# A change to a kernel

A Trainium2 kernel in raw Bass for eight cores. Each change is traced through the code before it is run; then its result is given, and at the end why.

## The inputs

From the reference program:

~~~python
kernel_name = 'mk_recurrent_d2_jaxref_1024_7e9f06'
~~~

The reference program's inputs, by name, type and shape, before any split over the cores:

~~~text
L0_attn_x: float32 [8, 4096, 1024]
L0_attn_a_param: float32 [1024]
L0_attn_w_in: float32 [8, 128, 128]
L0_attn_b_in: float32 [8, 128]
L0_attn_w_a: float32 [8, 128, 128]
L0_attn_b_a: float32 [8, 128]
L0_ffn_W1: float32 [4096, 1024]
L0_ffn_b1: float32 [4096]
L0_ffn_W2: float32 [1024, 4096]
L0_ffn_b2: float32 [1024]
L1_attn_ln_gamma: float32 [1024]
L1_attn_ln_beta: float32 [1024]
L1_attn_W_in: float32 [1024, 4232]
L1_attn_b_in: float32 [4232]
L1_attn_A_log: float32 [8]
L1_attn_D_skip: float32 [8]
L1_attn_dt_bias: float32 [8]
L1_attn_W_out: float32 [2048, 1024]
L1_attn_b_out: float32 [1024]
L1_ffn_w_gate: int32 [3072, 1024]
L1_ffn_w_up: int32 [3072, 1024]
L1_ffn_w_down: int32 [1024, 3072]
~~~

## The kernel

This version passes the check below. Parts that the changes do not touch are left out, as marked.

~~~python
import numpy as np
import concourse.bass as bass
import concourse.mybir as mybir
from concourse.bass_utils import run_bass_kernel_spmd
F32 = mybir.dt.float32
BF16 = mybir.dt.bfloat16
I32 = mybir.dt.int32
AF = mybir.ActivationFunctionType
ALU = mybir.AluOpType
AX = mybir.AxisListType
T = 4096
D = 1024
NB = 8
NC = 32
KEEP = 11264 + 192
# ... lines 16 to 18 left out
class Queue:
# ... lines 20 to 25 left out
    def due(self, toks):
        need = {}
        for sem, val in toks:
            if val > self.met.get(sem.name, 0) and val > need.get(sem.name, (None, 0))[1]:
# ... lines 30 to 33 left out
    def do(self, f, *toks, tok=True):
        self.items.append((f, self.due([t for t in toks if t is not None]), tok))
        if tok:
            self.n += 1
            return (self.sem, self.n)
        return None
    def last(self):
# ... lines 41 to 59 left out
class Prog:
    def __init__(self, nc):
# ... lines 62 to 64 left out
        self.PE = Queue(self.sem("s_pe"), False)
        self.DVE = Queue(self.sem("s_dve"), True)
        self.ACT = Queue(self.sem("s_act"), True)
        self.POOL = Queue(self.sem("s_pool"), False)
# ... lines 69 to 71 left out
    def slot(self, name):
        s = Slot(self.sem("d_" + name))
        self.slots.append(s)
        return s
    def dma(self, q, slot, out, in_, *toks):
        slot.n += 1
        sem = slot.sem
        q.do(lambda e: e.dma_start(out=out, in_=in_).then_inc(sem, 16), *toks, tok=False)
        return (sem, 16 * slot.n)
    def all_done(self):
        out = [q.last() for q in (self.PE, self.DVE, self.ACT, self.POOL)]
        return [t for t in out + [s.tok() for s in self.slots] if t is not None]
    def fence(self, queues=None):
        toks = self.all_done()
        for q in queues or (self.PE, self.DVE, self.ACT, self.POOL, self.SP):
            q.do(None, *toks, tok=False)
class Mem:
    def __init__(self, nc, at, end):
        self.nc, self.at, self.end = nc, at, end
    def get(self, name, shape, dt):
        size = int(np.prod(shape[1:])) * (2 if dt == BF16 else 4)
        at = (self.at + 31) // 32 * 32
        assert at + size <= self.end, f"{name}: {at + size - self.end} bytes too many"
        self.at = at + size
        return self.nc.alloc_sbuf_tensor_at(name, shape, dt, offset=at)
def build():
    nc = bass.Bass("TRN2", target_bir_lowering=False)
    P = Prog(nc)
    PE, DVE, ACT, POOL, SP = P.PE, P.DVE, P.ACT, P.POOL, P.SP
    def din(name, shape, dt=F32):
        return nc.dram_tensor(name, shape, dt, kind="ExternalInput").ap()
    def dmid(name, shape, dt):
        return nc.dram_tensor(name, shape, dt, kind="Internal").ap()
# ... lines 105 to 117 left out
    out = nc.dram_tensor("out", [T, D], F32, kind="ExternalOutput").ap()
    h1_d = dmid("h1", [2 * NB, 128, 32, 256], BF16)
    gt_d = dmid("gt", [NB, 8, 128, 2, 512], F32)
    x1_d = dmid("x1", [T, D], F32)
    x1T_d = dmid("x1t", [NB, 128, 8, 512], F32)
    st_d = dmid("st", [NB, 12, 128], F32)
    xn_d = dmid("xn1", [NB, 128, 8, 512], BF16)
# ... lines 125 to 132 left out
    keep = Mem(nc, base, base + KEEP)
    WB = base + KEEP
    X0 = WB + 32 * 4096
    N0 = X0 + 24 * 1024 + 32
    T0 = N0 + 16 * 1024
    S0 = T0 + 8 * 1024
    G0 = S0 + 16 * 1024
    def at(name, shape, dt, offset):
        return nc.alloc_sbuf_tensor_at(name, shape, dt, offset=offset)
    raw = [at(f"raw{k}", [128, 1024], F32, WB + 4096 * k) for k in range(32)]
    WW = at("WW", [128, 32, 2048], BF16, WB)
    WWf = at("WWf", [128, 32, 1024], F32, WB)
    Lh = [at(f"Lh{k}", [128, 1024], BF16, WB + 4096 * k) for k in range(32)]
    Hh = [at(f"Hh{k}", [128, 1024], BF16, WB + 4096 * k + 2048) for k in range(32)]
    psum = [nc.alloc_psum_tensor(f"ps{i}", [128, 512], F32) for i in range(8)]
    psbt = psum[5].bitcast(BF16)
    pf = [None] * 8
    idf = keep.get("idf", [128, 128], F32)
    idb = keep.get("idb", [128, 128], BF16)
    onesf = keep.get("onesf", [128, 128], F32)
    cons = keep.get("cons", [128, 116], F32)
    bcol, b1s, gam, bet = cons[:, 0:16], cons[:, 16:48], cons[:, 48:56], cons[:, 56:64]
    bz, dsk, cst, a_par = cons[:, 64:81], cons[:, 81:89], cons[:, 89:93], cons[:, 93:101]
    b2c = cons[:, 108:116]
    par_at = (keep.at + 31) // 32 * 32
    par = keep.get("par", [128, 64], F32)
    BCm = at("BCm", [128, 128], BF16, par_at)
    mu_all = keep.get("mu_all", [128, 32], F32)
    r_all = keep.get("r_all", [128, 32], F32)
# ... lines 162 to 180 stand in the diff
    mG = Mem(nc, G0, END)
    gw = mG.get("gw", [128, 16, 128], BF16)
    bst = mG.get("bst", [128, 4, 2, 6], F32)
    mv = mG.get("mv", [128, 4, 2], F32)
    ve = mG.get("ve", [128, 4], F32)
    rs = mG.get("rs", [128, 4], F32)
    acc = mG.get("acc", [128, 34], F32)
    thr = mG.get("thr", [128, 4], F32)
    s_c = P.slot("const")
    s_x = [P.slot(f"x{i}") for i in range(6)]
    s_w1 = [P.slot(f"w1_{i}") for i in range(32)]
    xtok = {}
    xfree = [None] * 6
    def a_load(n):
        if n < NC:
            i = n % 6
            xtok[n] = P.dma(SP, s_x[i], xt[i][:], x[n * 128:(n + 1) * 128, :], xfree[i])
    w1_tok = []
    for n in range(4):
        a_load(n)
    for k in range(32):
        fg, dc = k // 8, k % 8
        w1_tok.append(P.dma(SP, s_w1[k], raw[k][:], W1T[dc * 128:(dc + 1) * 128, fg * 1024:(fg + 1) * 1024]))
        if k == 0:
            t_c = P.dma(SP, s_c, cons[:], cons_d)
    s_gw = P.slot("gw")
    t_gw = P.dma(POOL, s_gw, gw.rearrange("p h j -> p (h j)"), gw_d)
    t = POOL.do(lambda g: g.memset(idf[:], 1.0))
    t_id = POOL.do(lambda g: g.affine_select(
        idf[:], idf[:], pattern=[[1, 128]], base=0, channel_multiplier=-1,
        compare_op=ALU.is_equal, fill=0.0), t)
    POOL.do(lambda g: g.memset(onesf[:], 1.0))
    POOL.do(lambda g: g.memset(mhalf[:], -0.5))
    t = POOL.do(lambda g: g.memset(tri[:], 1.0))
    t = POOL.do(lambda g: g.affine_select(
        tri[:], tri[:], pattern=[[1, 128]], base=0, channel_multiplier=-1,
        compare_op=ALU.is_ge, fill=0.0), t)
    t_const = POOL.do(lambda g: g.tensor_copy(idb[:], idf[:]), t_id)
# ... lines 219 to 223 left out
    def w1_sum(k):
        if k % 2:
            j = (k // 2) % 3
            t = junk_free[j] = ACT.do(lambda s: s.activation(
                hst[j].rearrange("p c f t -> p (c f t)"), raw[k][:], AF.Abs, accum_out=acc[:, k:k + 1]),
                w1_tok[k], junk_free[j])
        else:
            t = DVE.do(lambda v: v.tensor_reduce(acc[:, k:k + 1], raw[k][:], axis=AX.X, op=ALU.add,
                                                 apply_absolute_value=True), w1_tok[k])
        t_abs.append(t)
    def w_total(a0, a1, toks):
        return DVE.do(lambda v: v.tensor_reduce(acc[:, 33:34], acc[:, a0:a1], axis=AX.X, op=ALU.add), *toks)
    def w_threshold(col, bank, t):
        t = PE.do(lambda e: e.matmul(psum[bank][:, 0:1], onesf[:], acc[:, 33:34], start=True, stop=True),
                  t, t_const, pf[bank])
        t = DVE.do(lambda v: v.tensor_scalar(thr[:, col:col + 1], psum[bank][:, 0:1],
                                             0.5 / (4096 * 1024), 0.5e-8, op0=ALU.mult, op1=ALU.max), t)
# ... lines 241 to 243 left out
    def ternary(dst, src, col, *toks):
        t = DVE.do(lambda v: v.tensor_scalar(lt[:], src, thr[:, col + 1:col + 2], None, op0=ALU.is_lt),
                   lt_free[0], *toks)
        lt_free[0] = DVE.do(lambda v: v.scalar_tensor_tensor(dst, src, thr[:, col:col + 1], lt[:],
                                                             op0=ALU.is_gt, op1=ALU.subtract), t)
        return lt_free[0]
    def w1_tern(k, c0, n, H, *toks):
        src = raw[k][:, c0:c0 + n]
        t = ACT.do(lambda s: s.activation(H, src, AF.Sign, bias=thr[:, 0:1]), *toks)
        return DVE.do(lambda v: v.scalar_tensor_tensor(Lh[k][:, c0:c0 + n], src, thr[:, 0:1], H,
                                                       op0=ALU.is_gt, op1=ALU.min), t)
# ... lines 255 to 262 stand in the diff
    def a_stat(b, tt):
        n = b * 4 + tt
        i = n % 6
        for hf in range(2):
            t = DVE.do(lambda v, hf=hf: v.bn_stats(
                bst[:, tt, hf, :], xt[i][:, hf * 512:(hf + 1) * 512]), xtok[n])
        return DVE.do(lambda v: v.bn_aggr(mv[:, tt, :], bst[:, tt].rearrange("p a c -> p (a c)")), t)
    def a_rstd(t):
        t = DVE.do(lambda v: v.tensor_scalar_add(ve[:], mv[:, :, 1], EPS), t)
        return POOL.do(lambda g: g.tensor_tensor(rs[:], ve[:], mhalf[:, 0:4], op=ALU.pow), t, t_const)
    def a_apply(b, t_rs):
        for tt in range(4):
            n = b * 4 + tt
            i = n % 6
            lnx[n] = DVE.do(lambda v, tt=tt, i=i: v.tensor_scalar(
                xt[i][:], xt[i][:], mv[:, tt, 0:1], rs[:, tt:tt + 1],
                op0=ALU.subtract, op1=ALU.mult), t_rs)
    def a_trans(b, k):
        bk = 3 + k % 3
        for tt in range(4):
            n = b * 4 + tt
            t = PE.do(lambda e, tt=tt, n=n: e.transpose(
                psum[bk][:, tt * 128:(tt + 1) * 128], xt[n % 6][:, k * 128:(k + 1) * 128], idf[:]),
                pf[bk], lnx[n], t_const)
# ... lines 287 to 295 stand in the diff
                psum[6 + gi][:], gw[:, gi * 8 + k, :], xnT[b % 2][:, k, :], start=True, stop=True),
                t_gw, tr_evac[(b, k)], pf[6 + gi])
# ... lines 298 to 310 stand in the diff
    t_w1 = {}
    def a_ffn(b, ft):
        n = b * 32 + ft
        i = n % 3 if b < NB - 1 else ft % 8
        for dc in range(8):
            w = (t_w1h[(ft // 4, dc)] if ft < 8 else t_w1[(ft // 8, dc)], tr_evac[(b, dc)]) + ((pf[i],) if dc == 0 else ())
# ... lines 317 to 320 left out
        pf[i] = ACT.do(lambda s: s.activation(
            hst[j][:, :, ft % 2, :], psum[i].rearrange("p (c t) -> p c t", t=256), AF.Gelu,
            bias=b1s[:, ft:ft + 1]), t, hst_free[j])
        if ft % 2:
            f0 = ft - 1
            hst_free[j] = P.dma(SP, s_h[j], h1_d[b * 2:(b + 1) * 2, :, f0:f0 + 2, :].rearrange("c p f t -> p c (f t)"),
                                hst[j].rearrange("p c f t -> p c (f t)"), pf[i])
        if ft == 31:
            xnT_free[b % 2] = t
            h1st[b] = list(hst_free)
        if b == NB - 1 and ft in (7, 15):
            h1_free[ft // 8] = t
    s_w2 = [P.slot(f"w2{i}") for i in range(2)]
# ... lines 334 to 338 left out
    def a_w2load(n):
        if n < 64:
            f = n % 32
            w2_tok[n] = P.dma(POOL, s_w2[n % 2], wst[n % 2][:], W2T[f * 128:(f + 1) * 128, :], *w2free[n % 2])
    def a_w2():
# ... lines 344 to 353 left out
        if n < 32:
            t = DVE.do(lambda v: v.tensor_reduce(
                acc[:, f:f + 1], wst[i][:], axis=AX.X, op=ALU.add, apply_absolute_value=True), td)
# ... lines 357 to 370 left out
    t = ACT.do(lambda s: s.activation(pc(1), pc(1), AF.Exp, scale=-1.0), t)
    t = ACT.do(lambda s: s.activation(pc(1), pc(1), AF.Ln, bias=1.0), t)
    tA = ACT.do(lambda s: s.activation(cst[:, 3:4], cst[:, 2:3], AF.Exp))
    t = DVE.do(lambda v: v.scalar_tensor_tensor(pc(2), a_par, 0.0, pc(1), op0=ALU.max, op1=ALU.add), t)
    t = DVE.do(lambda v: v.tensor_scalar_add(pc(2), pc(2), 1e-3), t)
    DVE.do(lambda v: v.tensor_scalar_mul(pc(3), pc(2), -0.5), t)
    DVE.do(lambda v: v.tensor_scalar_mul(pc(4), pc(2), -1.0), t)
    t = DVE.do(lambda v: v.reciprocal(pc(7), pc(2)), t)
    DVE.do(lambda v: v.tensor_scalar(pc(5), pc(7), -2.0 * L1M, -1.0, op0=ALU.mult, op1=ALU.add), t)
    DVE.do(lambda v: v.tensor_scalar_mul(pc(6), pc(7), -2.0 * LN7), t)
# ... lines 381 to 388 stand in the diff
        if k == 5:
            t_rs = a_rstd(t_st)
        w1_sum(k)
        if k == 7:
            a_apply(0, t_rs)
            a_trans(0, 0)
        if k > 7 and k % 3 == 2:
            j = (k - 8) // 3
            if j < 7:
# ... lines 398 to 404 stand in the diff
    sgn = [at(f"sgn{i}", [128, 1024], BF16, S0 + 6144 + 2048 * i) for i in range(3)]
    sgn_free = [None] * 3
    t_w1h = {}
    for h in range(2):
        for dc in range(8):
            j = dc % 3
# ... lines 411 to 417 left out
    sv = [at("sv0", [128, 8, 512], F32, X0), at("sv1", [128, 8, 512], F32, S0)]
    gv = [at(f"gv{i}", [128, 512], F32, X0 + 16384 + 2048 * i) for i in range(2)]
    cl = [at("cl0", [128, 514], F32, X0 + 20480), at("cl1", [128, 514], F32, G0 + 2176)]
    rd = at("rd", [128, 512], F32, X0 + 22560)
    h1s = [WW[:, 8 * i:8 * i + 8, 0:1024] for i in range(2)]
    xr = [at(f"xr{i}", [128, 512], F32, T0 + 2048 * i) for i in range(3)]
    rd3 = at("rd3", [128, 512], F32, T0 + 6144)
    mG = Mem(nc, G0, END)
    wtl = mG.get("wtl", [128, 8, 136], BF16)
    gv += [at(f"gv{i}", [128, 512], F32, WB + 4096 * (26 + i)) for i in (2, 3)]
    rdl = [rd] + [at(f"rd{i}", [128, 512], F32, WB + 4096 * (29 + i)) for i in (1, 2)] + [rd3]
    s_gv = [P.slot(f"gv{i}") for i in range(4)]
    s_sv = [[P.slot(f"sv{i}_{j}") for j in range(2)] for i in range(2)]
# ... lines 431 to 433 left out
    rec_tok, scar_tok = {}, {}
# ... lines 435 to 441 left out
    def b_gvload(n):
        if n < NB * 8:
            i = gvi(n)
            gv_tok[n] = P.dma(SP, s_gv[i], gv[i][:], gt_d[n // 8, n % 8, :, 0, :], *gv_free[i], gt_tok[divmod(n, 8)])
    def b_svload(n):
        if n < NB * 8:
            b, k = divmod(n, 8)
            sv_tok[n] = P.dma(SP, s_sv[b % 2][k % 2], sv[b % 2][:, k, :], gt_d[b, k, :, 1, :],
                              *sv_free[b % 2][k // 4], *((sv_tok[n - 2],) if k > 1 else ()))
    rex = {}
    car_tok = [None] * 8
    scar = at("scar", [128, 8], F32, sst_at + 896)
    def b_recI(n):
        if n < NB * 8:
            ci_tok[n] = POOL.do(lambda g: g.tensor_copy(cl[n % 2][:, 0:2], car[:, n % 8, :]),
                                *cl_free[n % 2], car_tok[n % 8])
    def b_recA(n):
        b, k = divmod(n, 8)
        G, r, i, L = gv[gvi(n)], rdl[rdi(n)], rdi(n), cl[n % 2]
        lim = bass.AP(par[:].tensor, 48 + k, [[64, 128], [0, 512]])
        tc = DVE.do(lambda v: v.tensor_tensor_scan(
            L[:, 2:514], G[:], lim, L[:, 1:2], op0=ALU.add, op1=ALU.min), gv_tok[n], ci_tok[n])
        td = DVE.do(lambda v: v.tensor_sub(r[:], L[:, 1:513], L[:, 0:512]), tc, rd_free[i])
        car_tok[k] = POOL.do(lambda g: g.tensor_copy(car[:, k, :], L[:, 512:514]), tc)
        cl_free[n % 2] = (td, car_tok[k])
        ta = ACT.do(lambda s: s.activation(G[:], G[:], AF.Exp, scale=par[:, 32 + k:33 + k]), tc)
        tr = ACT.do(lambda s: s.activation(r[:], r[:], AF.Exp, scale=par[:, 24 + k:25 + k]), td)
        rex[n] = (ta, tr)
    def b_recM(n):
        G = gv[gvi(n)]
        ta, tr = rex[n]
        ta = ACT.do(lambda s: s.activation(G[:], G[:], AF.Ln, scale=-0.25, bias=zq[:, 1:2]), ta, t_q)
        ta = ACT.do(lambda s: s.activation(G[:], G[:], AF.Exp, scale=0.5), ta)
        rex[n] = (ta, tr)
    def b_recC(n):
        b, k = divmod(n, 8)
        G, r, i = gv[gvi(n)], rdl[rdi(n)], rdi(n)
        S = sv[b % 2][:, k, :]
        ta, tr = rex[n]
        tm = DVE.do(lambda v: v.tensor_mul(S, S, G[:]), ta, sv_tok[n])
        gv_free[gvi(n)] = (tm,)
        tm = DVE.do(lambda v: v.tensor_scalar_add(S, S, 1e-7), tm)
# ... lines 484 to 490 stand in the diff
    s_xo = [P.slot(f"xo{i}") for i in range(3)]
    xr_free = [None] * 3
    xr_tok = {}
    xo_tok = {}
    def b_load(n):
        if n < 2 * NB:
            h1_tok[n] = P.dma(SP, s_h1[n % 2], h1s[n % 2], h1_d[n].rearrange("p (a f) t -> p a (f t)", a=8),
                              h1_free[n % 2], *h1st[n // 2])
    def b_xload(g):
        if g < 2 * NC:
            xr_tok[g] = P.dma(SP, s_xr[g % 3], xr[g % 3][:], xT_d[g // 4, g % 4], xr_free[g % 3])
    def b_early(q):
        if q == 0:
            free = tuple(xfree)
            gv_free[0] = gv_free[1] = sv_free[0][0] = sv_free[0][1] = free
            rd_free[0] = xfree[(NB * 4 - 1) % 6]
            cl_free[0] = free
            cl_free[1] = (gate_tok[0],)
            rd_free[3] = thx_free[1]
            xr_free[0] = xr_free[1] = thx_free[0]
            xr_free[2] = thx_free[1]
# ... lines 512 to 533 left out
    for b in range(NB):
        nxt = b + 1 < NB
        for q in range(16):
# ... lines 537 to 543 left out
            if nxt:
# ... lines 545 to 556 left out
                if q in (3, 5, 14, 15):
                    a_load((b + 2) * 4 + (3, 5, 14, 15).index(q))
# ... lines 559 to 564 left out
    assert w2["n"] == 64
    endA = (PE.last(), DVE.last())
# ... lines 567 to 576 left out
    wn = [at(f"wn{i}", [128, 1024], BF16, N0 + 2048 * i) for i in range(8)]
    s_wr = [P.slot("winx"), P.slot("winz")]
    win_todo = [(dc, q) for q in (4, 3, 2) for dc in range(8)] + [(dc, 0) for dc in range(4)]
    win_todo += [(dc, 1) for dc in range(8)] + [(dc, 0) for dc in range(4, 8)]
    def b_winload(*toks):
        dc, q = win_todo.pop(0)
        c0 = q * 1024
        n = 136 if q == 4 else 1024
        win["t"] = P.dma(POOL, s_wr[q < 2], winp(dc, c0, n), Win[dc * 128:(dc + 1) * 128, c0:c0 + n], *endA, *toks)
        return win["t"]
    win = {}
    dn_tok = {}
    def b_down(g):
        hb, p = divmod(g, 4)
        bk = g % 6
        H = h1s[hb % 2].rearrange("p a (f t) -> p a f t", t=256)
        for e in range(2):
            fb = 2 * p + e
            for f in range(32):
                t = PE.do(lambda q, f=f, fb=fb, e=e: q.matmul(
                    psum[bk][:, e * 256:(e + 1) * 256], Hh[f][:, fb * 128:(fb + 1) * 128], H[:, f // 4, f % 4, :],
                    start=(f == 0), stop=(f == 31)),
                    h1_tok[hb], pf[bk], t_w2[f], tok=(f == 31 and e == 1))
        if p == 3:
            h1_free[hb % 2] = t
        dn_tok[g] = t
    def b_silu(g):
        p = g % 4
        bk = g % 6
        for e in range(2):
            sl = slice(e * 256, (e + 1) * 256)
            pf[bk] = ACT.do(lambda s, e=e, sl=sl: s.activation(
                psum[bk][:, sl], psum[bk][:, sl], AF.Silu, bias=b2c[:, 2 * p + e:2 * p + e + 1]), dn_tok[g])
    def b_tail(g):
        hb, p = divmod(g, 4)
        b, half = divmod(hb, 2)
        bk = g % 6
        S = sv[b % 2][:, 2 * p:2 * p + 2, half * 256:(half + 1) * 256]
        n = b * 8 + 2 * p
        tm = pf[bk] = DVE.do(lambda v: v.tensor_mul(S, S, psum[bk].rearrange("p (e t) -> p e t", e=2)),
                             pf[bk], rec_tok[n], rec_tok[n + 1], scar_tok[n], scar_tok[n + 1])
        X = xr[g % 3].rearrange("p (e t) -> p e t", e=2)
        ta = DVE.do(lambda v: v.tensor_add(X, X, S), tm, xr_tok[g])
        if half and p % 2:
# ... lines 621 to 627 stand in the diff
    zst = [at(f"zst{i}", [128, 4, 2, 128], BF16, T0 + 2048 * i) for i in range(2)]
    xst = [at(f"xst{i}", [128, 512], BF16, T0 + 4096 + 1024 * i) for i in range(2)]
    dts = at("dts", [128, 512], F32, S0)[64:72, :]
    Bf = at("Bf", [64, T], BF16, S0)
    CC = at("CC", [128, T], BF16, S0 + 8192)
    mG = Mem(nc, G0 + 2176, END)
# ... lines 634 to 640 stand in the diff
    def uTk(b, k):
# ... lines 642 to 676 stand in the diff
                                                 xq[i][:, c * 128:(c + 1) * 128], idf[:]),
                      xq_tok[j], pf[bk], tok=(c == 3))
        for c in range(4):
            td = DVE.do(lambda v, c=c: v.bn_stats(sst[:, c, k, :], psum[bk][:, c * 128:(c + 1) * 128]), t, st_prev[0])
        sst_tok[b] = td
        t = pf[bk] = ACT.do(lambda s: s.activation(xq[i][:], psum[bk][:], AF.Copy), td)
# ... lines 683 to 689 stand in the diff
        sl = slice(b * 4, (b + 1) * 4)
        t0 = DVE.do(lambda v: v.tensor_copy(st12[:, 0, :], smv[:, :, 0]), t)
        DVE.do(lambda v: v.tensor_copy(mu_all[:, sl], smv[:, :, 0]))
        DVE.do(lambda v: v.tensor_scalar_add(ssm[:, 0, :], smv[:, :, 1], EPS))
        t = DVE.do(lambda v: v.tensor_scalar(ssm[:, 1, :], smv[:, :, 1], 1.0 + EPS, EPS * EPS,
# ... lines 695 to 712 stand in the diff
        tu = DVE.do(lambda v: v.tensor_mul(U, X[:], rows[:, 2, :]), *uT_free[b % 2])
        xq_free[i] = (tu,)
        if k == 7:
            row_free[0] = (tu,)
        uT_tok[b] = ACT.do(lambda s: s.activation(U, U, AF.Identity, scale=gam[:, k:k + 1], bias=bet[:, k:k + 1]), tu)
        t = P.dma(POOL, s_xb[k % 2], xn_d[b, :, k, :], xb[k % 2][:], tx)
        xb_free[k % 2] = (t,)
        if k > 5:
            xn_tok[b] = xb_free[0] + xb_free[1]
# ... lines 722 to 725 left out
    s_bx = P.slot("bx")
# ... lines 727 to 732 left out
    for i in range(NC):
        m = 2 * i + 8
        last = i - (NC - 4)
# ... lines 736 to 738 left out
        if m + 2 < NB * 8:
# ... lines 740 to 750 left out
        if m < NB * 8:
# ... lines 752 to 755 left out
            for n in (m + 2, m + 3):
                b_svload(n)
        if i:
            b_xload(2 * i + 1)
            b_xload(2 * i + 2)
        if last == 0:
# ... lines 762 to 794 stand in the diff
    for e in range(2):
        b_silu(2 * NC - 2 + e)
    for e in range(2):
        b_tail(2 * NC - 2 + e)
    while win_todo:
        b_winload(PE.last())
    t_win = win["t"]
# ... lines 802 to 809 stand in the diff
        return tiles[3 * dc + c // 1024][:, c % 1024:c % 1024 + 128]
    gu_todo = [(half, dc, i) for half in range(2) for dc in range(8) for i in range(4)]
    s_gu = [P.slot("gu0"), P.slot("gu1")]
    t_gu = [None, None]
    def gu_load(*toks):
        half, dc, i = gu_todo.pop(0)
        src, c0, n, tile, d0 = ((wgT, 0, 1024, 0, 0), (wgT, 1024, 512, 1, 0),
                                (wuT, 0, 512, 1, 512), (wuT, 512, 1024, 2, 0))[i]
        t_gu[half] = P.dma(POOL, s_gu[half], (Hh, Lh)[half][3 * dc + tile][:, d0:d0 + n],
                           src[dc * 128:(dc + 1) * 128, half * 1536 + c0:half * 1536 + c0 + n], *toks)
# ... lines 820 to 824 left out
    s_z = [P.slot(f"z{i}") for i in range(2)]
    xst_free = [endB, endB]
    s_xs = [P.slot(f"xs{i}") for i in range(2)]
    dts_free = [endB]
    s_dt = P.slot("dt")
    dt_tok, bc_tok, btk_tok, z_tok, xs_tok = {}, {}, {}, {}, {}
    def c_small(b):
# ... lines 832 to 837 left out
        dt_tok[b] = P.dma(SP, s_dt, dt_d[b * 4:(b + 1) * 4].rearrange("c h t -> h c t"),
# ... lines 839 to 845 left out
        sl = slice(b * 512, (b + 1) * 512)
        ACT.do(lambda s: s.activation(Bf[:, sl], psum[i2][0:64, :], AF.Identity, bias=bz[0:64, 16:17]), t, *endB)
        ACT.do(lambda s: s.activation(CC[0:64, sl], psum[i2][64:128, :], AF.Identity, bias=bz[64:128, 16:17]))
        bc_tok[b] = pf[i2] = ACT.do(lambda s: s.activation(CC[64:128, sl], psum[i2][64:128, :], AF.Identity,
                                                           bias=bz[64:128, 16:17]))
# ... lines 851 to 856 left out
        pf[5] = btk_tok[b] = DVE.do(lambda v: v.tensor_copy(
            Btok[:, b * 4:(b + 1) * 4, :].rearrange("p c n -> p (c n)"), psbt[:, 0:256]), t)
    def c_z(b, ft):
# ... lines 860 to 866 left out
        pf[i] = ACT.do(lambda s: s.activation(
            zst[j][:, :, ft % 2, :], psum[i].rearrange("p (c t) -> p c t", t=128), AF.Silu,
            bias=bz[:, ft:ft + 1]), t, *z_free[j])
        if ft % 2:
            t = P.dma(SP, s_z[j], z_d[b * 4:(b + 1) * 4, :, ft - 1:ft + 1, :].rearrange("c p f t -> p c (f t)"),
# ... lines 872 to 877 left out
    def c_xs(b, tt, fb):
# ... lines 879 to 885 left out
        pf[i] = DVE.do(lambda v: v.tensor_add(xst[j][:], psum[i][:], WWf[:, 28 + fb, 0:512]),
                       t, *xst_free[j], t_bx)
        t = P.dma(SP, s_xs[j], xs_d[b * 4 + tt, :, fb * 512:(fb + 1) * 512], xst[j][:], pf[i])
# ... lines 889 to 892 left out
    def c_mid(g, bank):
        c0 = g * 16
        sl = P.slot(f"mid{g}")
        t = P.dma(SP, sl, R[0][:], dt_d[c0:c0 + 16].rearrange("c h t -> (c h) t"),
# ... lines 897 to 899 left out
        t1 = ACT.do(lambda s: s.activation(R[1][:], R[0][:], AF.Abs), t)
        t1 = ACT.do(lambda s: s.activation(R[1][:], R[1][:], AF.Exp, scale=-1.0), t1)
        t1 = ACT.do(lambda s: s.activation(R[1][:], R[1][:], AF.Ln, bias=1.0), t1)
        yield
        t = DVE.do(lambda v: v.scalar_tensor_tensor(R[0][:], R[0][:], 0.0, R[1][:], op0=ALU.max, op1=ALU.add), t1)
        t1 = DVE.do(lambda v: v.tensor_scalar(R[1][:], R[0][:], cst[:, 3:4], None, op0=ALU.mult), t, t_nA)
        zer = bass.AP(zq[:].tensor, 0, [[2, 128], [0, 128]])
        tL = DVE.do(lambda v: v.tensor_tensor_scan(R[2][:], R[1][:], zer, 0.0, op0=ALU.add, op1=ALU.add), t1)
        t_mid[("L", g)] = P.dma(SP, sl, L_d[c0:c0 + 16].rearrange("c h t -> (c h) t"), R[2][:], tL)
# ... lines 909 to 912 left out
        tw = ACT.do(lambda s: s.activation(R[1][:], R[0][:], AF.Exp, scale=-1.0, bias=R[2][:, 127:128]), tp)
        yield
        i = bank()
        PE.do(lambda e: e.transpose(psum[i][:, 0:128], R[0][:], idf[:]), tp, pf[i])
        PE.do(lambda e: e.transpose(psum[i][:, 128:256], R[1][:], idf[:]), tw)
        te = PE.do(lambda e: e.transpose(psum[i][0:1, 256:384], R[2][:, 127:128], idf[:]))
# ... lines 919 to 931 left out
    xg = [at("xg0", [128, 8, 512], BF16, X0), at("xg1", [128, 8, 512], BF16, N0)]
    Lb = [at("Lb0", [128, 8, 128], F32, X0 + 8192), at("Lb1", [128, 8, 128], F32, N0 + 8192)]
    xsc = [at("xsc0", [128, 2048], BF16, X0 + 12288), at("xsc1", [128, 2048], BF16, N0 + 12288)]
    zc = [at("zc0", [128, 16, 128], BF16, X0 + 16384), at("zc1", [128, 16, 128], BF16, T0)]
    yst = [at("yst0", [128, 16, 128], BF16, X0 + 20480), at("yst1", [128, 16, 128], BF16, T0 + 4096)]
    def hi(k):
        return WB + 4096 * k + 2048
    def lo(k):
        return WB + 4096 * k
# ... lines 941 to 952 left out
    s_sc = [[P.slot(f"sc{i}_{j}") for j in range(3)] for i in range(2)]
    sc_tok = {}
    sc_free = [[()] * 3 for _ in range(2)]
    def d_load(c):
# ... lines 957 to 959 left out
        sc_tok[c] = (
            P.dma(SP, s_sc[i][0], Lb[i][:], bass.AP(L_d.tensor, c * 1024, [[0, 128], [1, 1024]]).rearrange(
                "p (h t) -> p h t", t=128), *sc_free[i][0], t_mid[("L", c // 16)]),
            P.dma(SP, s_sc[i][1], xsc[i][:], xs_d[c], *sc_free[i][1], *xs_tok[c]),
            P.dma(SP, s_sc[i][2], zc[i][:], z_d[c], *sc_free[i][2], *z_tok[c // 4]))
# ... lines 965 to 983 left out
    def d_prep(c):
        i = c % 2
        g, cc = c // 16, c % 16
        sl = slice(c * 128, (c + 1) * 128)
        t = PE.do(lambda e: e.matmul(psum[7][:, 0:128], Bf[:, sl], CC[0:64, sl], start=True, stop=True), pf[7])
        t = pf[7] = DVE.do(lambda v: v.tensor_mul(BCm[:], psum[7][:, 0:128], tri[:]), t)
        bcb = bass.AP(BCm[:].tensor, 0, [[128, 128], [0, 8], [1, 128]])
        t = mx_free[i] = DVE.do(lambda v: v.tensor_mul(sct[:], Mx[i][:], bcb), t, mx_tok[c], sct_free[0])
        t1 = DVE.do(lambda v: v.tensor_add(sct[:], sct[:], DI[:]), t)
        for e in range(2):
            ccb = bass.AP(CC[:].tensor, 64 * e * T + c * 128, [[T, 64], [0, 4], [1, 128]])
            t2 = el_free[0] = DVE.do(lambda v, e=e, ccb=ccb: v.tensor_mul(
                Cx[64 * e:64 * e + 64, :, e, :], eL[64 * e:64 * e + 64], ccb), el_tok[c], cx_free[0], t_st0)
        btb = bass.AP(Btok[:].tensor, c * 64, [[NC * 64, 128], [0, 8], [1, 64]])
        wtb = bass.AP(wsT[g][:].tensor, cc * 8, [[128, 128], [1, 8], [0, 64]])
        t3 = DVE.do(lambda v: v.tensor_mul(Bw[:], btb, wtb), bw_free[0], btk_tok[c // 4])
        ready[c] = (t1, t2, t3)
# ... lines 1001 to 1003 left out
    s_y = [P.slot(f"y{i}") for i in range(2)]
    yt, y_tok = {}, {}
    def d_ypair(c, j):
        i = c % 2
        bk = 4 + j % 2
        X = xsc[i]
        for hf in range(2):
            PE.do(lambda q, hf=hf: q.matmul(
                psum[bk][:, hf * 256:(hf + 1) * 256], stb[:, j * 256 + hf * 128:j * 256 + (hf + 1) * 128],
                Cx[:, j].rearrange("p e t -> p (e t)"), start=True, stop=False),
                ready[c][1], stb_tok[0], pf[bk], tok=False)
            for e in range(2):
                h = 2 * j + e
                t = PE.do(lambda q, h=h, hf=hf, e=e: q.matmul(
                    psum[bk][:, hf * 256 + e * 128:hf * 256 + (e + 1) * 128],
# ... lines 1019 to 1022 left out
        pf[bk] = DVE.do(lambda v: v.tensor_mul(
            by_head(yst[i]), psum[bk].rearrange("p (f e t) -> p f e t", f=2, e=2), by_head(zc[i])),
            t, sc_tok[c][2], *yst_free[i])
        yt[c] = t
        if j == 3:
            cx_free[0] = sct_free[0] = t
            sc_free[i][2] = (pf[bk],)
            y_tok[c] = P.dma(POOL, s_y[i], y_d[c], yst[i][:], pf[bk])
            yst_free[i] = (y_tok[c],)
    def d_state(c, q):
# ... lines 1033 to 1040 left out
        for j in (2 * q, 2 * q + 1):
            S = stf[q][:, (j % 2) * 256:(j % 2 + 1) * 256]
            pf[6] = DVE.do(lambda v, j=j, S=S: v.scalar_tensor_tensor(
                S, S, decS[:, c, j:j + 1], psum[6][:, (j % 2) * 256:(j % 2 + 1) * 256],
                op0=ALU.mult, op1=ALU.add), t, t_mid[c // 16])
# ... lines 1046 to 1050 left out
    s_xg = [P.slot(f"xg{i}") for i in range(2)]
    xg_tok, xg_free = {}, [(), ()]
    def g_load(n):
        if n < 2 * NB:
            b = n % NB
            xg_tok[n] = P.dma(SP, s_xg[n % 2], xg[n % 2].rearrange("p k t -> p (k t)"),
                              xn_d[b].rearrange("p k t -> p (k t)"), *xg_free[n % 2], *xn_tok[b])
# ... lines 1058 to 1073 stand in the diff
            if q < 16:
                c_xs(b, q // 4, q % 4)
            else:
                c_z(b, q - 16)
            if q == 1:
                c_btok(b)
            if b == NB - 1:
                if q == 0:
                    free = row_free[0] + xb_free[0] + xb_free[1] + uT_free[0]
                    xg_free[0] = free
                    sc_free[0] = [free] * 3
# ... lines 1085 to 1090 stand in the diff
                    d_prep(0)
            if b == 4 and q % 5 == 2 and q < 30:
                if q == 2:
                    mid = c_mid(0, c_bank)
                next(mid)
    assert gu_todo[0][0] == 1
    endC = (PE.last(), DVE.last(), ACT.last()) + z_tok[NB - 1] + xs_tok[NC - 1]
    xg_free[1] = (PE.last(),)
    sc_free[1] = [endC] * 3
    yst_free[1] = endC
    s_wd = P.slot("wd")
    s_wo = P.slot("wo")
    wd = Hh[0:24]
    wo = [Lh[k] for k in (28, 29, 30, 31)]
    wo.append(at("wo_g", [128, 1024], BF16, G0))
    wo.append(at("wo_x", [128, 1024], BF16, X0 + 6144))
# ... lines 1107 to 1111 left out
    s_hg = [P.slot(f"hg{i}") for i in range(3)]
    hg_tok = {}
    gcnt = [0]
    def g_ft(p, b, ft):
        n = p * NB + b
# ... lines 1117 to 1124 left out
        pf[i] = ts = ACT.do(lambda s: s.activation(sg[i][:], psum[i][:], AF.Silu, scale=1.0 / 127.0),
# ... lines 1126 to 1132 left out
        if ft % 2:
            f0 = p * 12 + ft - 1
            t2 = P.dma(POOL, s_hg[j], hg_d[b * 4:(b + 1) * 4, :, f0:f0 + 2, :].rearrange("c p f t -> p c (f t)"),
                       hgs[j].rearrange("p c f t -> p c (f t)"), pf[2 + i])
            hgs_free[j] = (t2,)
# ... lines 1138 to 1140 left out
    hl = [at(f"hl{i}", [128, 24, 128], BF16, o) for i, o in enumerate((X0, X0 + 8192, N0 + 8192))]
    yl = [at(f"yl{i}", [128, 16, 128], BF16, o) for i, o in enumerate((X0 + 16384, X0 + 20480, T0))]
    xl = [at(f"xl{i}", [128, 1024], F32, o) for i, o in enumerate((S0, S0 + 4096, T0 + 4096))]
    bo = at("bo", [128, 1024], F32, S0 + 8192)
    sx = [at(f"sx{i}", [128, 512], F32, S0 + 12288 + 2048 * i) for i in range(2)]
    gx = [at(f"gx{i}", [128, 512], F32, N0 + 2048 * i) for i in range(2)]
    s_e = [[P.slot(f"e{i}_{j}") for j in range(4)] for i in range(3)]
    e_tok = {}
    e_free = [[()] * 3 for _ in range(3)]
    def e_loady(n):
        e_tok[(0, n)] = P.dma(SP, s_e[n % 3][0], yl[n % 3][:], y_d[n], *e_free[n % 3][0], y_tok[n])
    def e_loadh(n):
        e_tok[(1, n)] = P.dma(SP, s_e[n % 3][1], hl[n % 3][:], hg_d[n], *e_free[n % 3][1],
                              *hg_tok[n // 4], *hg_tok[NB + n // 4])
    def e_loadx(n):
        e_tok[(2, n)] = P.dma(SP, s_e[n % 3][2], xl[n % 3][:], x1_d[n * 128:(n + 1) * 128, :], *e_free[n % 3][2],
                              *x1_tok[n // 4])
    def wo_load(*toks):
        f = wo_todo.pop(0)
        wot["t"] = P.dma(POOL, s_wo, wo[f][:], Wo[f * 128:(f + 1) * 128, :], *toks)
    wot = {}
    d_load(1)
    for n in range(2 * NB):
        p, b = n // NB, n % NB
        g_load(n + 1)
        if n == 2 * NB - 1:
            e_free[0][1] = xg_free[0]
            e_loadh(0)
        for q in range(2):
# ... lines 1170 to 1192 left out
            if n < 4:
                for _ in range(4):
                    gu_load(*endC[:1])
            elif n < 7 and len(wo_todo) > 11:
                wo_load(endC[0], endC[1])
            elif NB <= n < NB + 4:
                for _ in range(3):
                    fd = wd_todo.pop(0)
                    t_wd = P.dma(POOL, s_wd, wd[fd][:], wdT[fd * 128:(fd + 1) * 128, :], *endP)
            if c == NC - 2:
# ... lines 1203 to 1209 left out
                s_bo = P.slot("bo")
                t_bo = P.dma(SP, s_bo, bo[:], bass.AP(bo_r.tensor, 0, [[0, 128], [1, 1024]]), *e_free[0][2])
# ... lines 1212 to 1215 left out
        if n == NB - 1:
            endP = (PE.last(),)
    while wo_todo:
        wo_load(PE.last())
# ... lines 1220 to 1233 left out
    def e_down(n, hf):
# ... lines 1235 to 1237 left out
        sl = slice(hf * 512, (hf + 1) * 512)
        for f in range(24):
            td = PE.do(lambda e, f=f: e.matmul(psum[bd][:], hl[i][:, f, :], wd[f][:, sl],
# ... lines 1241 to 1245 left out
    def e_out(n, hf):
# ... lines 1247 to 1249 left out
        sl = slice(hf * 512, (hf + 1) * 512)
        for f in range(16):
            to = PE.do(lambda e, f=f: e.matmul(psum[bo_][:], yl[i][:, f, :], wo[f][:, sl],
# ... lines 1253 to 1257 left out
        X = xl[i][:, sl]
        t = DVE.do(lambda v: v.tensor_scalar(sx[k][:], X, mu_all[:, n:n + 1], r_all[:, n:n + 1],
                                             op0=ALU.subtract, op1=ALU.mult), e_tok[(2, n)], *sx_free[k])
        t = DVE.do(lambda v: v.tensor_add(sx[k][:], sx[k][:], bo[:, sl]), t, t_bo)
        t = pf[bo_] = DVE.do(lambda v: v.tensor_add(sx[k][:], sx[k][:], psum[bo_][:]), t, to)
        tg = pf[bd] = ACT.do(lambda s: s.activation(gx[k][:], psum[bd][:], AF.Silu,
                                                    scale=1.0 / (127.0 * 127.0)), ed_tok[g], *gx_free[k])
# ... lines 1265 to 1283 left out
    with nc.Block() as block:
        @block.gpsimd
        def _(e):
            POOL.play(e)
        @block.sync
        def _(e):
            SP.play(e)
        @block.tensor
        def _(e):
            PE.play(e)
        @block.vector
        def _(e):
            DVE.play(e)
        @block.scalar
        def _(e):
# ... lines 1299 to 1332 left out
~~~

## The check

Each version is built for the chip and then run in the instruction-level simulator with its race detector on. The run must end, and the outputs must be finite and agree with the reference within bounds. A version can fail by a data race, a semaphore race, a deadlock, NaN or inf, wrong values, a read of memory that it has not written, or a refusal by the build. The simulator fills memory that was never written with NaN and refuses most reads of bytes that still belong to an earlier tile.

## Change 1, to the kernel above

~~~diff
--- before.py
+++ after.py
@@ -162,19 +162,23 @@
     mhalf = keep.get("mhalf", [128, 8], F32)
     zq = keep.get("zq", [128, 2], F32)
     car = keep.get("car", [128, 8, 2], F32)
+    btok_at = (keep.at + 31) // 32 * 32
     Btok = keep.get("Btok", [128, NC, 64], BF16)
+    ws_at = (keep.at + 31) // 32 * 32
     wsT, LpT, sst_at = [], [], 0
     for i in range(2):
         sst_at = (keep.at + 31) // 32 * 32
         wsT.append(keep.get(f"wsT{i}", [128, 128], F32))
         LpT.append(keep.get(f"LpT{i}", [128, 128], F32))
     decS = keep.get("decS", [128, NC, 4], F32)
+    di_at = (keep.at + 31) // 32 * 32
     DI = keep.get("DI", [128, 8, 128], BF16)
     tri = keep.get("tri", [128, 128], BF16)
     xt = [at(f"xt{i}", [128, 1024], F32, X0 + 4096 * i) for i in range(6)]
     xnT = [at(f"xnT{i}", [128, 8, 512], BF16, N0 + 8192 * i) for i in range(2)]
-    thx = [at(f"thx{i}", [128, 2, 512], F32, o)
-           for i, o in enumerate((T0, T0 + 4096, X0 + 16384, X0 + 20480))]
+    thx = [at(f"thx{i}", [128, 2, 512], F32, T0 + 4096 * i) for i in range(2)]
+    thx0 = [at(f"thx0_{i}", [128, 2, 512], F32, o) for i, o in enumerate((
+        X0 + 16384, X0 + 20480, N0 + 8192, N0 + 12288, btok_at, ws_at))] + thx
     hst = [at(f"hst{i}", [128, 2, 2, 256], BF16, S0 + 2048 * i) for i in range(3)]
     wst = [at(f"wst{i}", [128, 1024], F32, S0 + 6144 + 4096 * i) for i in range(2)]
     lt = at("lt", [128, 1024], BF16, S0 + 14336)
@@ -255,8 +259,8 @@
     lnx = {}
     xnT_free = [None, None]
     tr_evac = {}
-    thx_free = [None] * 4
-    s_gt = [P.slot(f"gt{i}") for i in range(4)]
+    thx_free = [None] * 2
+    s_gt = [P.slot(f"gt{i}") for i in range(8)]
     gate_tok = {}
     gt_tok = {}
     h1st = {}
@@ -287,9 +291,10 @@
             if k == 7:
                 xfree[n % 6] = t
         tr_evac[(b, k)] = ACT.do(lambda s: s.activation(xnT[b % 2][:, k, :], psum[bk][:], AF.Copy),
-                                 t, xnT_free[b % 2])
+                                 t, xnT_free[b % 2], *(xn1_free if b == 1 else ()))
     def a_gates(b, k):
-        j = k % 2 if b else k % 4
+        j = k % 2
+        G, fr = (thx[j], thx_free[j]) if b else (thx0[k], None)
         bk = 3 + k % 3
         for gi in (1, 0):
             gate_tok[gi] = PE.do(lambda e, gi=gi: e.matmul(
@@ -298,13 +303,17 @@
         th = {}
         for gi in (1, 0):
             th[gi] = pf[6 + gi] = ACT.do(lambda s, gi=gi: s.activation(
-                thx[j][:, 1 - gi, :], psum[6 + gi][:], AF.Tanh, scale=0.5,
-                bias=bcol[:, 8 * gi + k:8 * gi + k + 1]), gate_tok[gi], thx_free[j], t_par)
-        t1 = DVE.do(lambda v: v.tensor_scalar(thx[j][:, 0, :], thx[j][:, 0, :],
+                G[:, 1 - gi, :], psum[6 + gi][:], AF.Tanh, scale=0.5,
+                bias=bcol[:, 8 * gi + k:8 * gi + k + 1]), gate_tok[gi], fr, t_par)
+        t1 = DVE.do(lambda v: v.tensor_scalar(G[:, 0, :], G[:, 0, :],
                                               par[:, 40 + k:41 + k], 1.0, op0=ALU.max, op1=ALU.add), th[1], t_par)
         t2 = pf[bk] = DVE.do(lambda v: v.scalar_tensor_tensor(
-            thx[j][:, 1, :], thx[j][:, 1, :], 1.0, psum[bk][:], op0=ALU.add, op1=ALU.mult), th[0])
-        thx_free[j] = gt_tok[(b, k)] = P.dma(POOL, s_gt[j], gt_d[b, k], thx[j][:], t1, t2)
+            G[:, 1, :], G[:, 1, :], 1.0, psum[bk][:], op0=ALU.add, op1=ALU.mult), th[0])
+        if b:
+            thx_free[j] = gt_tok[(b, k)] = P.dma(POOL, s_gt[j], gt_d[b, k], G[:], t1, t2)
+        else:
+            gt0[k] = (t1, t2)
+    gt0 = {}
     h1_free = [None, None]
     hst_free = [None] * 3
     s_h = [P.slot(f"h{i}") for i in range(3)]
@@ -381,8 +390,6 @@
     t_nA = DVE.do(lambda v: v.tensor_scalar_mul(cst[:, 3:4], cst[:, 3:4], -1.0), tA)
     t_bdt = DVE.do(lambda v: v.tensor_add(cst[:, 0:1], cst[:, 0:1], cst[:, 1:2]))
     t_par = DVE.do(lambda v: v.tensor_scalar_mul(bcol, bcol, 0.5))
-    for h in range(8):
-        DVE.do(lambda v, h=h: v.tensor_scalar_mul(DI[:, h, :], idf[:], dsk[:, h:h + 1]), t_const)
     for k in range(2, 32):
         if k < 6:
             t_st = a_stat(0, k - 2)
@@ -398,7 +405,11 @@
                 a_trans(0, j + 1)
             a_gates(0, j)
     hst_free = list(junk_free)
-    xfree[4], xfree[5] = thx_free[2:]
+    for k in range(8):
+        gt_tok[(0, k)] = P.dma(POOL, s_gt[(k + 2) % 8], gt_d[0, k], thx0[k][:], *gt0[k], w1_tok[31])
+    xfree[4], xfree[5] = gt_tok[(0, 0)], gt_tok[(0, 1)]
+    xn1_free = (gt_tok[(0, 2)], gt_tok[(0, 3)])
+    thx_free = [gt_tok[(0, 6)], gt_tok[(0, 7)]]
     for n in range(4, 8):
         a_load(n)
     t_thr1 = w_threshold(0, 7, w_total(0, 32, t_abs))
@@ -484,7 +495,8 @@
         init = 0.0 if b == 0 else scar[:, k:k + 1]
         rec_tok[n] = rd_free[i] = DVE.do(lambda v: v.tensor_tensor_scan(
             S, r[:], S, init, op0=ALU.mult, op1=ALU.add), tm, tr, scar_tok.get(n - 8))
-        scar_tok[n] = POOL.do(lambda g: g.tensor_copy(scar[:, k:k + 1], S[:, 511:512]), rec_tok[n])
+        scar_tok[n] = POOL.do(lambda g: g.tensor_copy(scar[:, k:k + 1], S[:, 511:512]), rec_tok[n],
+                              gt_tok[(0, 5)])
     s_h1 = [P.slot(f"h1l{i}") for i in range(2)]
     h1_tok = {}
     s_xr = [P.slot(f"xr{i}") for i in range(3)]
@@ -621,7 +633,8 @@
             sv_free[b % 2][p // 2] = (ta,)
         xr_free[g % 3] = xo_tok[g] = P.dma(POOL, s_xo[g % 3], x1T_d[b, :, 2 * p:2 * p + 2, half * 256:(half + 1) * 256],
                                            X, ta)
-    xq = [at(f"xq{i}", [128, 512], F32, o) for i, o in enumerate((X0, X0 + 2048, X0 + 4096, X0 + 6144, T0 + 6144))]
+    xq = [at(f"xq{i}", [128, 512], F32, o) for i, o in enumerate(
+        (X0, X0 + 2048, X0 + 4096, X0 + 6144, T0 + 6144, *(WB + 4096 * k for k in range(24, 28))))]
     rows = at("rows", [128, 3, 512], F32, X0 + 8192)
     xb = [at(f"xb{i}", [128, 512], BF16, X0 + 14336 + 1024 * i) for i in range(2)]
     uT0 = at("uT0", [128, 8, 512], BF16, X0 + 16384)
@@ -634,7 +647,7 @@
     R = [mG.get(f"R{i}", [128, 128], F32) for i in range(3)]
     Bw = mG.get("Bw", [128, 8, 64], BF16)
     sst = at("sst", [128, 4, 8, 6], F32, sst_at)
-    srow = at("srow", [12, 128], F32, G0 + 2176 + 1536)
+    srow = at("srow", [12, 128], F32, di_at)
     smv = at("smv", [128, 4, 2], F32, sst_at + 768)
     ssm = at("ssm", [128, 2, 4], F32, sst_at + 800)
     st12 = at("st12", [128, 3, 4], F32, sst_at + 832)
@@ -642,35 +655,40 @@
         if b % 2 == 0:
             return uT0[:, k, :]
         return Lh[8 + k // 2][:, (k % 2) * 512:(k % 2) * 512 + 512]
-    s_xq = [P.slot(f"xq{i}") for i in range(5)]
-    s_xw = [P.slot(f"xw{i}") for i in range(5)]
+    lnq = [("s", b, k, 5 + (b * 8 + k) % 4) for b in range(2) for k in range(8)]
+    lnq += [("a", 0, k, k % 4) for k in range(8)]
+    for b in range(NB):
+        if b + 2 < NB:
+            lnq += [("s", b + 2, k) for k in range(8)]
+        if b + 1 < NB:
+            lnq += [("a", b + 1, k) for k in range(8)]
+    lnq = [e if len(e) == 4 else e + ((n - 24) % 5,) for n, e in enumerate(lnq)]
+    s_xq = [P.slot(f"xq{i}") for i in range(9)]
+    s_xw = [P.slot(f"xw{i}") for i in range(9)]
     s_xb = [P.slot(f"xb{i}") for i in range(2)]
     s_row = [P.slot("row0"), P.slot("row1")]
-    xq_free = [()] * 5
+    xq_free = [()] * 9
     xq_tok = {}
     xq_n = [0, 0]
-    x1_tok, xn_tok, row_tok = {}, {}, {}
+    x1_tok, xn_tok, row_tok, st_tok = {}, {}, {}, {}
     row_free, st_prev = [()], [None]
     xb_free = [(), ()]
     sst_tok = {}
     uT_tok = {}
     uT_free = [(), ()]
-    def xqi(j):
-        return j % 4 if j < 16 else j % 5
     def c_load():
         j = xq_n[0]
-        if j >= 16 * NB:
+        if j >= len(lnq):
             return
         xq_n[0] += 1
-        b, k = j // 16, j % 8
-        i = xqi(j)
+        _, b, k, i = lnq[j]
         xq_tok[j] = P.dma(POOL, s_xq[i], xq[i][:], x1T_d[b, :, k, :], *xq_free[i],
                           *(xo_tok[b * 8 + h * 4 + k // 2] for h in range(2)))
-    def c_stat(b, k):
+    def c_stat():
         j = xq_n[1]
         xq_n[1] += 1
-        assert j % 16 == k and j // 16 == b
-        i = xqi(j)
+        kind, b, k, i = lnq[j]
+        assert kind == "s"
         bk = 6 + k % 2
         for c in range(4):
             t = PE.do(lambda e, c=c: e.transpose(psum[bk][:, c * 128:(c + 1) * 128],
@@ -683,7 +701,7 @@
         xq_free[i] = (P.dma(POOL, s_xw[i], x1_d[b * 512:(b + 1) * 512, k * 128:(k + 1) * 128].rearrange(
             "(c p) f -> p c f", p=128), xq[i].rearrange("p (c f) -> p c f", f=128), t),)
         x1_tok[b] = x1_tok.get(b, ()) + xq_free[i]
-    def c_rows(b, *toks):
+    def c_rowa(b):
         for c in range(4):
             t = DVE.do(lambda v, c=c: v.bn_aggr(smv[:, c, :], sst[:, c].rearrange("p a c -> p (a c)")), sst_tok[b])
         st_prev[0] = t
@@ -695,18 +713,23 @@
                                              op0=ALU.mult, op1=ALU.add))
         t = POOL.do(lambda g: g.tensor_tensor(st12[:, 1:3, :].rearrange("p a c -> p (a c)"),
                                               ssm.rearrange("p a c -> p (a c)"), mhalf[:], op=ALU.pow), t)
+        return t0, t
+    def c_rowb(b, t0, t):
+        sl = slice(b * 4, (b + 1) * 4)
         DVE.do(lambda v: v.tensor_copy(r_all[:, sl], st12[:, 1, :]), t)
         t = PE.do(lambda e: e.transpose(psum[7][0:12, 0:128], st12.rearrange("p a c -> p (a c)"), idf[:]),
                   t, t0, pf[7])
-        t = pf[7] = DVE.do(lambda v: v.tensor_copy(srow[:], psum[7][0:12, 0:128]), t, row_tok.get(b - 1), *toks)
-        t = P.dma(POOL, s_row[0], st_d[b], srow[:], t)
+        t = pf[7] = DVE.do(lambda v: v.tensor_copy(srow[:], psum[7][0:12, 0:128]), t, st_tok.get(b - 1),
+                           gt_tok[(0, 5)])
+        st_tok[b] = P.dma(POOL, s_row[0], st_d[b], srow[:], t)
+    def c_rowl(b):
         row_tok[b] = P.dma(POOL, s_row[1], rows.rearrange("p a t -> p (a t)"),
-                           bass.AP(st_d.tensor, b * 1536, [[0, 128], [1, 1536]]), t, *row_free[0])
-    def c_app(b, k):
+                           bass.AP(st_d.tensor, b * 1536, [[0, 128], [1, 1536]]), st_tok[b], *row_free[0])
+    def c_app():
         j = xq_n[1]
         xq_n[1] += 1
-        assert j % 16 == 8 + k and j // 16 == b
-        i = xqi(j)
+        kind, b, k, i = lnq[j]
+        assert kind == "a"
         X, U = xq[i], uTk(b, k)
         t = DVE.do(lambda v: v.tensor_sub(X[:], X[:], rows[:, 0, :]), xq_tok[j], row_tok[b])
         tx = DVE.do(lambda v: v.tensor_mul(xb[k % 2][:], X[:], rows[:, 1, :]), t, *xb_free[k % 2])
@@ -762,33 +785,33 @@
             free = sv_free[0][0] + sv_free[0][1] + (rec_tok[NB * 8 - 1],)
             xq_free[0:4] = [free] * 4
             row_free[0] = xb_free[0] = xb_free[1] = uT_free[0] = free
+            c_rowl(0)
             for _ in range(4):
                 c_load()
             t_bx = P.dma(SP, s_bx, WWf[:, 28:32, 0:512], bass.AP(binx.tensor, 0, [[0, 128], [512, 4], [1, 512]]),
                          rec_tok[NB * 8 - 1])
-        for e in range(2):
-            b_down(2 * i + e)
-            if last == 0 and e == 1:
-                for k in range(4):
-                    c_stat(0, k)
-                for k in range(4):
-                    c_load()
-            if last == 1 and e == 1:
-                for k in range(4, 8):
-                    c_stat(0, k)
-            if last == 2 and e == 0:
-                c_rows(0, scar_tok[NB * 8 - 1], car_tok[7])
-                for k in range(4):
-                    c_load()
-            if last == 3:
-                for k in range(4 * e, 4 * e + 4):
-                    c_app(0, k)
-                    if e == 0:
-                        c_load()
-        if last < 0 and len(win_todo) > 12:
+        if 6 <= i < 9:
+            c_load()
+        b_down(2 * i)
+        if i in (17, 25):
+            ln_t = c_rowa((i - 17) // 8)
+        if 9 <= i < 25:
+            c_stat()
+            if i < 22:
+                c_load()
+        if i in (18, 26):
+            c_rowb((i - 18) // 8, *ln_t)
+        if last > 0:
+            for _ in range((3, 3, 2)[last - 1]):
+                c_app()
+                c_load()
+        b_down(2 * i + 1)
+        if last < 0 and len(win_todo) > 16:
             t = b_winload()
             if len(win_todo) == 16:
                 t_winx = t
+        elif i >= 26 and len(win_todo) > 12:
+            b_winload(*(xq_free[5] + xq_free[6] + xq_free[7] + xq_free[8]))
         if last >= 2:
             for _ in range(4):
                 b_winload(dn_tok[2 * (NC - 2) - 1])
@@ -802,8 +825,7 @@
     endB = (PE.last(), DVE.last(), ACT.last()) + tuple(xr_free)
     xq_free[4] = endB
     uT_free[1] = endB
-    for _ in range(5):
-        c_load()
+    c_rowl(1)
     def gu(half, which, dc, ft):
         c = which * 1536 + ft * 128
         tiles = (Hh, Lh)[half]
@@ -1058,16 +1080,19 @@
     for b in range(NB):
         c_small(b)
         for q in range(32):
-            if b + 1 < NB:
-                if q in (0, 1, 2, 3, 4, 9, 10, 11):
-                    c_stat(b + 1, (0, 1, 2, 3, 4, 9, 10, 11).index(q))
-                if q in (5, 6, 7, 8, 9, 13, 14, 15):
-                    c_load()
-                if q == 12:
-                    c_rows(b + 1)
-                if q in (20, 21, 23, 24, 26, 27, 29, 30):
-                    c_app(b + 1, (20, 21, 23, 24, 26, 27, 29, 30).index(q))
-                    c_load()
+            if q % 2 == 0 and (b + 2 < NB if q < 16 else b + 1 < NB):
+                if q < 16:
+                    c_stat()
+                else:
+                    c_app()
+                c_load()
+            if b + 2 < NB:
+                if q == 18:
+                    ln_t = c_rowa(b + 2)
+                if q == 22:
+                    c_rowb(b + 2, *ln_t)
+                if q == 31:
+                    c_rowl(b + 2)
             if b < 2 and q % 2 == 0 or b == 0 and q < 16:
                 if gu_todo and gu_todo[0][0] == 0:
                     gu_load(endB[0])
@@ -1085,6 +1110,10 @@
                     yst_free[0] = free
                     d_load(0)
                     g_load(0)
+                if q == 4:
+                    for h in range(8):
+                        t_di = DVE.do(lambda v, h=h: v.tensor_scalar_mul(DI[:, h, :], idf[:], dsk[:, h:h + 1]),
+                                      t_const, st_tok[NB - 1])
                 if q == 8:
                     d_decay(0)
                 if q == 16:
~~~

### Trace

1. The diff by hunk.
- Adds `btok_at`, `ws_at`, `di_at`. `thx` shrinks to two tiles and `thx0` gives block 0 eight.
- `s_gt` grows to 8 slots, `thx_free` shrinks to 2.
- `tr_evac` takes `xn1_free` at b = 1. `a_gates` picks its tile by b and defers block 0's stores through `gt0`.
- The DI build leaves the prologue. Block 0's stores come after the W1 loop, behind `w1_tok[31]`.
- `scar` copies and `srow` wait for `gt_tok[(0, 5)]`. `srow` moves to `di_at`.
- `xq` gets tiles 5 to 8 at `WB + 4096 * 24..27`, and the list `lnq` drives loads, stats and applies.
- `c_rows` splits into `c_rowa`, `c_rowb`, `c_rowl`. Phase B runs stats for blocks 0 and 1, and phase C runs two blocks ahead.
- Win loads change pace. DI is built at b = 7, q = 4.

2. Tile sizes of `thx0`. Each tile is 2·512·4 = 4096 bytes. Btok is 32·64·2 = 4096, an exact fit. From `ws_at`: four [128,128] F32 tiles take 2048, decS 512, DI 2048, so 4608 in all. Tile 5 ends 512 bytes before `tri`, which POOL filled at the start. Tiles 0 and 1 are xt[4] and xt[5], tiles 2 and 3 are xnT[1], tiles 6 and 7 are `thx`. Nothing shares bytes with another tile of block 0.

3. Who reuses those bytes?
- Loads 0 to 3 use only xt[0..3]. Loads 4 and 5 wait on `xfree[4], xfree[5]`, which are stores 0 and 1.
- The first xnT[1] write is at b = 1 and waits on `xn1_free`, stores 2 and 3. The name is evaluated only when b == 1, after its assignment.
- Gates at (1, 0) and (1, 1) wait on stores 6 and 7, and slots (6+2)%8 = 0 and 1 match `s_gt[j]`. No two DMAs are in flight on one of these semaphores.
- Btok is written in phase C, after `b_gvload(4)` took `gt_tok[(0, 4)]` and its consumers ran.

4. Are all eight `gt0` entries made? k = 8, 11, ..., 29 gives j = 0..7. `w1_tok[31]` comes from SP DMAs issued without a wait on these stores, so the POOL wait closes no cycle.

5. Tile 5 against scar, sst and srow. `sst_at` is ws_at + 1024 and scar lies at +1920. The scar copy carries `gt_tok[(0, 5)]`. The sst writes (+1024 to +1792) name no such token. Could they overtake the store? The stat consumes `xq_tok`, whose load waits on `xo_tok`, from `ta`, from `tm`, which waits on `scar_tok[n]`, itself behind the store. That chain orders it. scar (+896 to +928 from `sst_at`) is disjoint from sst, smv, ssm and st12 (end +880), so stats may run while the recurrence lives.

6. `srow` and DI. `srow` no longer overlaps cl[1], so early row work is safe from the recurrence. DI is rewritten after `st_tok[NB - 1]`, set at b = 5, q = 22, so the key exists. `t_di` is never passed on. Is the later DI read ordered? `d_prep` adds DI after `t`, a DVE token issued later than all eight DI writes. Reaching that count needs their increments too, so the same-engine read is covered.

7. Loads and stats in phase B. `lnq` entries 0..15 are stats with tiles 5..8. Loads at i = 6, 7, 8 give j = 0..2, and i = 9..21 give 13 more, up to j = 15. Stats at i = 9..24 are 16. At i = 9 stat 0 is followed by load 3 (tile 8). At i = 10 stat 1 is followed by load 4 into tile 5, already released by stat 0's store. Load 8 at i = 14 needs xo_tok 8 and 12. The silu and tail calls inside the loop are left out, but the closing pair after the loop handles 2·NC−2 and 2·NC−1, so the lag is about one iteration.

8. Are the bytes of tiles 5 to 8 free? The printed phase B users of the low halves, the Win loads aside, are h1s at rows 0..15, gv2 and gv3 at 28 and 29, rd1 and rd2 at 30 and 31, and the binx load (`t_bx`) at 28..31. Old W1 weights in rows 24..27 were last read by PE in phase A; `xo_tok` descends from a phase B matmul, and the Trainium skill's page TensorE: Matmul & The Clock Gate states that matmuls start and complete in program order. `winp` is left out. Win loads go 40 to 16 over i = 0..23. At i = 26..29 four more wait on `xq_free[5..8]`, final since stat 15 at i = 24. Counts then run 12, 8, 4, as before. `t_winx` is still set at 16.

9. Aggregation. i = 17 calls `c_rowa(0)` before stat 8 overwrites sst, and that stat waits `st_prev[0]`. i = 25 does block 1 after its last stat at 24. `c_rowb(0)` at i = 18 uses bank 7 after stat 9, also bank 7, waiting `pf[7]`. `b_down` uses banks g % 6, so 6 and 7 are separate.

10. Applies for block 0. At i = 28 `row_free[0]` is set, then `c_rowl(0)` and loads 16..19 go to tiles 0..3. Applies number 3+3+2 = 8, with loads 20..27. Load 24 takes (24−24)%5 = 0, released by apply 20. Load 28 (tile 4) occurs in phase C with `xq_free[4] = endB`.

11. A removed wait: old `c_rows` took `scar_tok[63]` and `car_tok[7]`. Does that expose cl[0] under uT0? POOL's last car copy from cl[0] (n = 62) reads X0+22528..22536, which is uT0 slice k = 6. That apply falls at i = 31. The tail of g = 59 waits on `scar_tok[62]` and `scar_tok[63]`, later POOL counts than the car copy, and with the lag of step 7 it runs on DVE before this. Slices 0..5 miss those bytes, while `free` includes `rec_tok[63]` for gv and the remaining cl reads. The suspicion closes, resting on the lag of the left-out tail calls.

12. Phase C. q = 0, 2, ..., 14 are stats of b+2 and q = 16..30 applies of b+1, the order of `lnq`. For b = 6 only applies run; for b = 7 neither. The asserts hold, with loads four ahead over five tiles. Rows for b+2 load at q = 31, after apply k = 7 at q = 30 set `row_free`. `c_rowl(1)` runs between phases with `st_tok[1]` from i = 26. Between `c_rowa` at q = 18 and `c_rowb` at q = 22 nothing writes st12 except POOL's own pow, which is awaited. x1_d stores on `s_xw` never double up, since each tile's next load awaits its store.

13. Semaphores grow by 12. All waits name tokens made earlier in program order, so the POOL queue cannot close a cycle.

14. Weighing. The riskiest access is the uT0 slice over cl[0] after the dropped wait, closed by `scar_tok[n + 1]` in `b_tail`. Next is xq over rows 24..27, closed by the `xo_tok` waits and the `xq_free[5]`..`[8]` waits of the late Win loads. No fault is found; the forecast is a pass, with residual doubt over the unseen `winp`.

Verdict before the run: it passes the check (chance of passing: 83 in 100).

### Result

The version passed the check. It also gave the right result on a Trainium2 chip.

## Why change 1 passed

A near version failed with a data race:

~~~text
RaceCondition: Single-core race (core 0)
READ(sst_241) without proper synchronization with prior op WRITE(sst_241) which is DVE instruction #766, but this READ is only synchronized with DVE instructions through #764.
Prior Instruction I-22213 : DVE BNStats wait:S[s_pe]>=686 out=[dt.float32@sst_241_set:[[192, 128], [1, 6]]] in=[dt.float32@ps6_set:[[512, 128], [1, 128]]]  update:S[s_dve]++1
Current Instruction I-22217 : DVE BNStatsAggregate out=[dt.float32@smv_243_set:[[8, 128], [1, 2]]] in=[dt.float32@sst_241_set:[[192, 128], [1, 48]]]  update:S[s_dve]++1
~~~

From that version to this one:

~~~diff
--- before.py
+++ after.py
@@ -794,10 +794,10 @@
             c_load()
         b_down(2 * i)
+        if i in (17, 25):
+            ln_t = c_rowa((i - 17) // 8)
         if 9 <= i < 25:
             c_stat()
             if i < 22:
                 c_load()
-        if i in (17, 25):
-            ln_t = c_rowa((i - 17) // 8)
         if i in (18, 26):
             c_rowb((i - 18) // 8, *ln_t)
~~~

`sst` has no buffer per block: `c_stat` writes `sst[:, c, k, :]` for either block. Spreading the stats puts stat 8, block 1's first (k = 0), at i = 17, in the iteration that aggregates block 0.

In this version `c_rowa((i - 17) // 8)` precedes `c_stat()`. Its `bn_aggr` waits for `sst_tok[0]`, the last write of stat 7 at i = 16. It then sets `st_prev[0] = t`, which stat 8's `bn_stats` take as a wait. Both directions of the reuse are ordered.

The near version has the two calls swapped. Stat 8 then runs while `st_prev[0]` is still `None` and overwrites the k = 0 entries. `c_rowa(0)` still waits only for `sst_tok[0]`, which is older. The message shows this: `BNStatsAggregate` reads 48 elements of `sst`, is ordered through DVE #764 only, and the `BNStats` of #766 wrote `sst` from `ps6`, the bank for even k. The instruction is likely stat 8's first write.

The deciding rule shows in the message: a DVE read needs a wait or an explicit drain covering the earlier DVE write. The Trainium skill's VectorE page agrees that DRAIN does not make a same-engine read-after-write safe. By the code, a wait alone would not mend the swapped order, since block 0's k = 0 statistics would already be block 1's (not run).

The trace in hindsight. The forecast was right. Step 9 decided it: "`c_rowa(0)` before stat 8 overwrites sst, and that stat waits `st_prev[0]`" is the order that the near version breaks. Step 14 ranked the uT0 slice over cl[0] as riskiest, while the near version failed on sst. Recounted: 16 stats at i = 9..24, loads 0..15 at i = 6..21, 8 applies with loads 20..27, `win_todo` 40 to 16 to 12 to 8 to 4, and 4608 bytes from `ws_at`. Steps 7 and 11 rested on the left-out silu and tail calls inside the loop, step 8 on the left-out `winp`. The pass leaves no simulator race in either place, and the separate chip run gave the right result.

To carry over. When per-block statistics in one shared buffer are spread over loop iterations, find the iteration where one block's aggregation meets the next block's first write. Check that the aggregation is issued first and that the write waits for it.
